# A change to a kernel

A Trainium2 kernel in Tile. Each change is traced through the code before it is run; then its result is given, and at the end why.

## The inputs

From the reference program:

~~~python
kernel_name = 'mk_sandwich_d1_jaxref_r4_7a4c79'
_drawn_inputs = setup_inputs
def setup_inputs(seed: int=0):
    np.random.seed(seed)
    _w = jnp.asarray
    def _L0_attn_setup():
        import jax, jax.numpy as jnp
        import numpy as np
        B, N, D = (8, 256, 256)
        H = 16
        HD = D // H
        key = jax.random.key(seed)
        ks = jax.random.split(key, 5)
        s = 0.02
        return {'x': jax.random.normal(ks[0], (B, N, D), dtype=jnp.float32), 'w_attn': jax.random.normal(ks[1], (D, 3 * D), dtype=jnp.float32) * s, 'b_attn': jnp.zeros((3 * D,), dtype=jnp.float32), 'w_proj': jax.random.normal(ks[2], (D, D), dtype=jnp.float32) * s, 'b_proj': jnp.zeros((D,), dtype=jnp.float32)}
    _L0_attn_in = _L0_attn_setup()
    def _L0_ffn_setup():
        import jax, jax.numpy as jnp
        import numpy as np
        D_IN, D_HID = (256, 1024)
        def _ternary(key, shape):
            return jax.random.randint(key, shape, -1, 2).astype(jnp.float32)
        def _tlin(x, w, s):
            return jnp.einsum('bsi,oi->bso', x, w) * s
        key = jax.random.key(seed)
        ks = jax.random.split(key, 12)
        inv = lambda fan: 1.0 / np.sqrt(fan).astype(np.float32)
        return {'x': jax.random.normal(ks[0], (4, 512, D_IN), dtype=jnp.float32), 'w1_w': _ternary(ks[1], (D_HID, D_IN)), 'w1_s': jax.random.uniform(ks[2], (D_HID,), dtype=jnp.float32) * inv(D_IN), 'w2_w': _ternary(ks[3], (D_HID, D_IN)), 'w2_s': jax.random.uniform(ks[4], (D_HID,), dtype=jnp.float32) * inv(D_IN), 'h1_w': _ternary(ks[5], (D_HID, D_HID)), 'h1_s': jax.random.uniform(ks[6], (D_HID,), dtype=jnp.float32) * inv(D_HID), 'h2_w': _ternary(ks[7], (D_HID, D_HID)), 'h2_s': jax.random.uniform(ks[8], (D_HID,), dtype=jnp.float32) * inv(D_HID), 'w3_w': _ternary(ks[9], (D_IN, D_HID)), 'w3_s': jax.random.uniform(ks[10], (D_IN,), dtype=jnp.float32) * inv(D_HID)}
    _L0_ffn_in = _L0_ffn_setup()
    _d = {'L0_attn_x': _L0_attn_in['x'], 'L0_attn_w_attn': _L0_attn_in['w_attn'], 'L0_attn_b_attn': _L0_attn_in['b_attn'], 'L0_attn_w_proj': _L0_attn_in['w_proj'], 'L0_attn_b_proj': _L0_attn_in['b_proj'], 'L0_ffn_w1_w': _L0_ffn_in['w1_w'], 'L0_ffn_w1_s': _L0_ffn_in['w1_s'], 'L0_ffn_w2_w': _L0_ffn_in['w2_w'], 'L0_ffn_w2_s': _L0_ffn_in['w2_s'], 'L0_ffn_h1_w': _L0_ffn_in['h1_w'], 'L0_ffn_h1_s': _L0_ffn_in['h1_s'], 'L0_ffn_h2_w': _L0_ffn_in['h2_w'], 'L0_ffn_h2_s': _L0_ffn_in['h2_s'], 'L0_ffn_w3_w': _L0_ffn_in['w3_w'], 'L0_ffn_w3_s': _L0_ffn_in['w3_s']}
    _x0 = _d['L0_attn_x']
    _d['L0_attn_x'] = jax.random.normal(jax.random.fold_in(jax.random.key(seed), 1), (1, 4096, 256), dtype=_x0.dtype)
    del _x0
    return _d
def setup_inputs(seed=0):
    import zlib
    import numpy as np
    out = dict(_drawn_inputs(seed))
    spreads = {'L0_attn_b_attn': (0.0, 0.1), 'L0_attn_b_proj': (0.0, 0.1)}
    factors = {}
    for name, (base, spread) in spreads.items():
        noise = np.random.default_rng([zlib.crc32(name.encode()), seed]).standard_normal(out[name].shape)
        drawn = base * np.exp(spread * noise) if base else spread * noise
        out[name] = jnp.asarray(drawn.astype(out[name].dtype))
    for name, factor in factors.items():
        out[name] = (out[name] * factor).astype(out[name].dtype)
    return out
~~~

## The kernel

This version passes the check below. Parts that the changes do not touch are left out, as marked.

~~~python
from collections import deque
from contextlib import ExitStack
from itertools import chain, cycle
import concourse.bass as bass
import concourse.tile as tile
from concourse import mybir
from concourse._compat import with_exitstack
from concourse.masks import make_identity
F32 = mybir.dt.float32
F32R = mybir.dt.float32r
AF = mybir.ActivationFunctionType
ALU = mybir.AluOpType
AX = mybir.AxisListType
PSUM = bass.MemoryType.PSUM
P = 128
QB = 512
NT = QB // P
# ... lines 18 to 23 stand in the diff
class Background:
    BESIDE, PE, ACT, HEAD = "beside", "pe", "act", "head"
# ... lines 26 to 31 stand in the diff
            self.beside()
            done = next(gen, False)
        return done
    def add(self, name, gen, size, products=0):
        self.work.append([name, gen, size, True, products])
    def run(self, job):
        job[2] = max(job[2] - 1, 0)
        job[4] -= job[3] == self.PE
        job[3] = self.piece(job[1])
        if job[3] is False:
            self.work.remove(job)
        return job[3] is not False
    def step(self):
        while self.work:
            if self.run(self.work[0]):
                return
    def pace(self, left):
        for _ in range(-(-sum(size for _, _, size, *_ in self.work) // left)):
            self.step()
    def beat(self, slack, places):
        crowded = sum(job[4] for job in self.work) > places
        acts = min(slack + 1, 3) if slack else int(crowded)
        clear = True
        for job in list(self.work):
            if job[3] == self.ACT:
                while acts and job[3] == self.ACT:
                    acts -= 1
                    self.run(job)
            elif job[3] == self.PE:
# ... lines 61 to 66 stand in the diff
    def finish(self, name=None):
        while self.work and (name is None or any(w[0] == name for w in self.work)):
            self.step()
@with_exitstack
def sandwich_kernel(
    ctx: ExitStack,
# ... lines 73 to 89 left out
):
    nc = tc.nc
    S, D = x.shape
    F = w1.shape[1]
    H = 16
    HD = D // H
    HW = 32
    VW = HD + 1
    G = H // 4
    NB = S // QB
    DC = D // P
    FC = F // P
    SCALE = HD ** -0.5
    const = ctx.enter_context(tc.tile_pool(name="const", bufs=1))
    lent = []
    xpool = ctx.enter_context(tc.tile_pool(name="xpool", bufs=3))
    scratch = ctx.enter_context(
        tc.tile_pool(name="scratch", bufs=1, space=bass.MemoryType.DRAM)
    )
    stat = ctx.enter_context(tc.tile_pool(name="stat", bufs=3))
    def rows(src, j):
        return src[j * QB : (j + 1) * QB, :].rearrange("(t p) d -> p t d", p=P)
# ... lines 112 to 114 left out
        return t
    x1 = [
        scratch.tile([QB, D], F32, tag=f"x1_{j}", name=f"x1_{j}") for j in range(NB)
# ... lines 118 to 130 stand in the diff
        for key, src in sources.items()
    }
    ident = const.tile([P, P], F32, tag="ident", name="ident")
    make_identity(nc, ident)
    nc.vector.tensor_reduce(
        other, ident.rearrange("p (h e) -> p e h", e=HW)[:, HD, :], AX.X, ALU.add
    )
    nc.vector.tensor_scalar(other, other, -1.0, 1.0, ALU.mult, ALU.add)
    neghalf = const.tile([P, NT], F32, tag="neghalf", name="neghalf")
# ... lines 140 to 177 left out
    pieces = ctx.enter_context(tc.tile_pool(name="pieces", bufs=1))
    def piece(tag, name, dtype=F32):
        return pieces.tile([P, QB], dtype, tag=tag, name=name)
# ... lines 181 to 186 left out
    for key, at in (("h1", 0), ("h2", FC)):
# ... lines 188 to 197 left out
    PREP, PROJECT, NORM = 26, 28, 12
    def project(j, room):
        last = j == NB - 1
# ... lines 201 to 203 left out
        heads = weighed[j].rearrange("g (h e) n -> (g h) e n", e=HW)
        nc.sync.dma_start(out=sums, in_=heads[:, HD, :].rearrange("h (a n) -> h a n", a=8))
        for _ in range(5 if 1 < j < NB - 1 else 3):
# ... lines 207 to 219 left out
        for _ in range(4):
# ... lines 221 to 228 left out
        for half in range(0, NT, 2):
# ... lines 230 to 259 left out
        if not last:
            for t in range(NT):
# ... lines 262 to 264 left out
                yield Background.ACT if t < NT - 1 else True
        rstd = (layernorm_rstd if last else rstd_of)(mv)
        for t in range(NT):
            (normalize if last else shift_and_scale)(
                y[:, t, :], y[:, t, :], mv, rstd, t, nc.gpsimd
            )
            nc.gpsimd.tensor_tensor(y[:, t, :], y[:, t, :], xj[:, t, :], ALU.add)
# ... lines 272 to 291 stand in the diff
            for _ in range(3):
                yield True
        else:
            xb[j] = early
        xj = xb[j]
        mv = stat.tile([P, NT, 2], F32, tag="mv", name=f"mvf_{j}")
        for t in range(NT):
            layernorm_stats(xj[:, t, :], mv, t)
            yield True
        rstd = layernorm_rstd(mv)
        xh = room.tokens(j)
        for t in range(NT):
            normalize(xh[:, t, :], xj[:, t, :], mv, rstd, t)
# ... lines 305 to 311 stand in the diff
                    pts[c][:, t * P : (t + 1) * P], xh[:, t, c * P : (c + 1) * P], ident
                )
        done(pts)
        yield True
    ALL_ENGINES = {
        mybir.EngineType.PE,
# ... lines 318 to 330 left out
    def attention(shared):
        xT0, W = [], {}
        if not shared:
            xb.clear()
            xb.update({j: load_block(j) for j in range(2)})
        with ExitStack() as actx:
            aw = actx.enter_context(tc.tile_pool(name="aw", bufs=1))
            kv = actx.enter_context(tc.tile_pool(name="kv", bufs=1))
            wk2 = actx.enter_context(tc.tile_pool(name="wk2", bufs=2))
# ... lines 340 to 357 stand in the diff
                    return [wk1.tile([P, DC, QB], F32, tag=t, name=f"{t}o_{j}") for t in ("o", "T")]
                def tokens(self, j):
                    return wk1.tile([P, NT, D], F32, tag="y", name=f"y_{j}")
            wqk = [piece(f"wqk{d}", f"wqk{d}") for d in range(DC)]
            for d in range(DC):
# ... lines 363 to 395 left out
                )
                return ones, identr, mask
            ones, identr, mask = (None,) * 3 if shared else constants()
# ... lines 399 to 405 stand in the diff
                for j in range(NB)
# ... lines 407 to 413 stand in the diff
                        ps,
                        lhsT=wqk[d][:, i * D + c * P : i * D + (c + 1) * P],
                        rhs=xTs[j][:, d, :],
                        start=(d == 0),
                        stop=(d == DC - 1),
# ... lines 419 to 447 left out
            def queries(j, g):
                qT[j, g] = [
                    load_rows(f"q{pr}", f"q{pr}_{j}_{g}", "q", j, 4 * g + 2 * pr) for pr in range(2)
                ]
            chunks = [(n, c) for n in range(G * NB) for c in range(n // G + 1)]
            RING = 2 * NB
            kT, asked = {}, [0]
            def keys(n, c):
                for pr in range(2):
                    kT[n, c, pr] = load_rows(
                        f"k{asked[0] % RING}_{pr}", f"k{n}_{c}_{pr}", "k", c, 4 * (n % G) + 2 * pr
# ... lines 459 to 465 stand in the diff
                        return
                    keys(*chunks[asked[0]])
                    if n >= 2 * G:
                        return
            xTs = {}
            def prep(j, engine=nc.gpsimd):
# ... lines 472 to 476 left out
                ahead = j < 2
# ... lines 478 to 506 left out
                lent.append(True)
                nc.scalar.copy(xT, ps)
                yield Background.PE
                for s in "kq":
                    for c in range(DC):
# ... lines 512 to 518 stand in the diff
                            nc.tensor.matmul(
                                ps[:, t, :],
                                lhsT=xT[:, c, (half + t) * P : (half + t + 1) * P],
                                rhs=wv[:, c, :],
                                start=(c == 0),
                                stop=(c == DC - 1),
                            )
                    lent.append(True)
                    nc.scalar.copy(
                        v_heads[:, half : half + 2, :, 0:HD],
                        ps.rearrange("p t (h d) -> p t h d", d=HD),
# ... lines 530 to 542 stand in the diff
                    mx = stat.tile([P, 4, NB], F32, tag="mx", name=f"mx_{j}_{g}_{t}")
                    for c in range(j + 1):
# ... lines 545 to 551 stand in the diff
                    self.diagonal = c == j
                def products(self):
                    j, g, t, c, pr = self.at
                    n = self.n
                    for i, ps in enumerate(self.ps.values()):
                        r = slice(i * P // 2, (i + 1) * P // 2)
                        nc.tensor.matmul(
                            ps[:, 0:n],
                            lhsT=qT[j, g][pr][r, t * P : (t + 1) * P],
                            rhs=kT[G * j + g, c, pr][r, 0:n],
                            start=True,
                            stop=True,
                        )
                def finish(self, hold=False):
                    j, g, t, c, pr = self.at
                    n = self.n
                    heads = list(self.ps.items())
                    if hold:
                        h, ps = heads.pop(0)
                        held = const.tile(
                            [P, QB], F32, tag=f"xT0{'hl'[c % 2]}", name=f"held_{j}_{g}_{t}_{c}"
# ... lines 573 to 580 stand in the diff
                                held[:, 0:n],
                                held[:, 0:n],
                                -3.0e38,
# ... lines 584 to 586 left out
                                accum_out=self.mx[:, h, c : c + 1],
# ... lines 588 to 606 left out
                    neg, mcol = self.neg, self.mcol
# ... lines 608 to 612 left out
                    high = stat.tile([P, NT, 4], F32R, tag="high", name=f"high_{j}_{g}")
                    nc.vector.tensor_copy(high, neg)
                    col = mcol.rearrange("p t (i pr e) -> p t pr i e", i=2, pr=2)
                    by_pair = [a.rearrange("p t (pr i) -> p t pr i", pr=2) for a in (neg, high)]
# ... lines 617 to 653 stand in the diff
                        nc.tensor.matmul(
                            ps[:, t * P : (t + 1) * P],
                            lhsT=self.mcol[:, t, :],
# ... lines 657 to 664 left out
            class ScoreUnit:
                def __init__(self, j, g, kt, pr, alone=False):
                    self.at = j, g, kt, pr
                    c, tt = divmod(kt, NT)
                    self.k = kT[G * j + g, c, pr][:, tt * P : (tt + 1) * P]
                    self.diagonal = c == j
                    self.q0 = tt * P if self.diagonal else 0
                    name = f"s_{j}_{g}_{kt}_{pr}"
                    if alone:
                        self.ps = [bank(f"{name}_{i}") for i in range(2)]
                    else:
                        both = ps_s.tile([P, 2, QB], F32, tag="s", name=name)
                        self.ps = [both[:, i, :] for i in range(2)]
                    self.sources = [p[:, None, :] for p in self.ps] if alone else [both]
                def products(self):
                    j, g, kt, pr = self.at
                    for m in range(1 if shared else 2):
                        for i in range(2):
                            r = slice(i * P // 2, (i + 1) * P // 2)
                            nc.tensor.matmul(
                                self.ps[i][:, self.q0 :],
                                lhsT=ones[pr][r, :] if m else self.k[r, :],
                                rhs=(mT[j, g] if m else qT[j, g][pr])[r, self.q0 :],
# ... lines 688 to 693 stand in the diff
                    e = ep.tile([P, 2, QB], F32, tag="e", name=f"e_{j}_{g}_{kt}_{pr}")
                    at = 0
                    for ps in self.sources:
                        n = ps.shape[1]
                        nc.scalar.activation(
# ... lines 699 to 705 stand in the diff
                        at = e[:, :, q0 : q0 + P]
                        nc.gpsimd.affine_select(
                            out=at,
                            in_=at,
                            compare_op=ALU.is_ge,
                            fill=0.0,
                            base=0,
                            pattern=[[0, 2], [1, P]],
                            channel_multiplier=-1,
                        )
                    return e
# ... lines 717 to 723 stand in the diff
                    if not self.queue or self.queue[0][0] > now:
# ... lines 725 to 730 stand in the diff
                        o = (4 * g + h) * VW
                        nc.tensor.matmul(
# ... lines 733 to 760 stand in the diff
            def halve_weights():
                places = [
                    (key, (slice(c * P, (c + 1) * P), slice(o, o + PW)))
                    for key, src in sources.items()
                    for c in range(src.shape[0] // P)
                    for o in range(0, src.shape[1], PW)
# ... lines 767 to 777 left out
                for n, (key, at) in enumerate(places):
# ... lines 779 to 783 left out
                    hi = wk2.tile([P, PW], F32R, tag="wh", name="wh")
                    nc.gpsimd.tensor_copy(hi, w)
                    nc.gpsimd.tensor_tensor(w, w, hi, ALU.subtract)
                    nc.gpsimd.tensor_scalar(w, w, 0.0, None, ALU.is_equal)
                    nc.gpsimd.tensor_tensor(fit, fit, w, ALU.mult)
# ... lines 789 to 803 stand in the diff
            def first_features(pts):
                xT0.extend(
                    const.tile([P, DC, QB], F32R, tag=f"xT0{p}", name=f"xT0{p}") for p in "hl"
                )
                for c in range(DC):
                    hi, lo = (t[:, c, :] for t in xT0)
                    nc.scalar.copy(hi, pts[c])
                    nc.vector.tensor_tensor(lo, pts[c], hi, ALU.subtract)
            items = [(j, g) for j in range(NB) for g in range(G)]
            count = [NT * (j + 1) for j, g in items]
            first = [sum(count[:n]) for n in range(len(items) + 1)]
            stream = (pair for item in items for pair in maxima(*item))
            rows_due = deque()
            def issue(unit, **how):
# ... lines 818 to 824 stand in the diff
                    rows_due.popleft()[1].to_rows()
            ahead, begun_pair, item = [], [], (0, 0)
            def unit_beside():
                j, g = item
                if not begun_pair and 1 <= j < NB - 1 and g < G - 1 and len(ahead) < NT:
                    begun_pair.extend(next(stream))
                    ahead.append(1)
                if begun_pair:
                    issue(MaxUnit(*begun_pair.pop(0)))
            values = Values()
            alone = cycle((False, False, True))
            issued = now = 0
# ... lines 837 to 845 left out
            nc.vector.tensor_tensor(bp, bp, ps, ALU.add)
            for j in range(2):
                work = prep(j, (nc.vector, nc.gpsimd)[j])
                while bg.piece(work) is not False:
                    pass
                if j == 0:
# ... lines 852 to 929 stand in the diff
            f1 = fctx.enter_context(tc.tile_pool(name="f1", bufs=1))
            f2 = fctx.enter_context(tc.tile_pool(name="f2", bufs=2))
            hp = fctx.enter_context(tc.tile_pool(name="hp", bufs=2 if halves else 3))
            ps_f = fctx.enter_context(tc.tile_pool(name="ps_f", bufs=6, space=PSUM))
            ps_t = fctx.enter_context(tc.tile_pool(name="ps_t", bufs=2, space=PSUM))
            fctx.enter_context(tc.manual_schedule(engines=ALL_ENGINES))
            def single(ap):
                return ap.bitcast(F32R) if halves else ap
# ... lines 938 to 943 stand in the diff
                    return [
                        t for i in range(parts, 3) for t in activations(DC, f"oi{i}_{parts}")
                    ]
# ... lines 947 to 952 left out
            room, bg = Room(), Background()
# ... lines 954 to 1031 left out
                    in_=y[:, ts, :],
                )
            for j in range(NB):
                xT = xTs[j]
# ... lines 1036 to 1043 stand in the diff
                    za, = linear("w1", [oc], xT, DC, f"za{parts}_{j}")
                    zb, = linear("w2", [oc], xT, DC, f"zb{parts}_{j}")
                    sl = f2.tile([P, QB], F32, tag="sl", name=f"sl{parts}_{j}_{oc}")
                    nc.scalar.activation(sl, za, AF.Silu, scale=s1[:, oc : oc + 1])
# ... lines 1048 to 1053 left out
                if j + 1 < NB:
                    norm = norm_block(j + 1, room, keep_features(j + 1), early)
# ... lines 1056 to 1091 left out
                for t, ps in chain(outputs(range(2), 2), *(outputs([t]) for t in range(2, NT))):
                    nc.vector.tensor_tensor(y[:, t, :], ps[:, 0:D], s3, ALU.mult)
                    layernorm_stats(y[:, t, :], mv, t)
                    if j == NB - 1:
                        one = slice(t, t + 1)
                        due.append((j, y, mv, one, layernorm_rstd(mv[:, one, :])))
                        while len(due) > (t < NT - 1):
                            leave(*due.pop(0))
# ... lines 1100 to 1111 stand in the diff
    import numpy as np
    import concourse.bacc as bacc
    from concourse.bass_utils import run_bass_kernel_spmd
# ... lines 1115 to 1129 left out
    args = [
        nc.dram_tensor(k, v.shape, mybir.dt.from_np(v.dtype), kind="ExternalInput").ap()
# ... lines 1132 to 1138 left out
~~~

## The check

Each version is built for the chip and then run in the instruction-level simulator with its race detector on. The run must end, and the outputs must be finite and agree with the reference within bounds. A version can fail by a data race, a semaphore race, a deadlock, NaN or inf, wrong values, a read of memory that it has not written, or a refusal by the build. The simulator fills memory that was never written with NaN and refuses most reads of bytes that still belong to an earlier tile. Tile gives a tile its slot at its first write; tiles of one tag take their slots in the order in which the code first writes them, while other ready work may be reordered; a deadlock over slots is found when the kernel is built.

## Change 1, to the kernel above

~~~diff
--- before.py
+++ after.py
@@ -18,6 +18,7 @@
 NEG = -1.0e30
 EPS = 1e-5
 LEAST = 2.0**-12
+RISE = 24.0
 LAG = 2
 EARLY = 2
 LEAD = 3
@@ -26,6 +27,7 @@
     def __init__(self, beside=lambda: None):
         self.work = deque()
         self.beside = beside
+        self.at = 0
     def piece(self, gen):
         done = next(gen, False)
         while done == self.BESIDE:
@@ -61,6 +63,21 @@
                 if clear and (slack or crowded):
                     self.run(job)
                     slack = crowded = 0
+            elif clear or job[3] != self.HEAD:
+                self.run(job)
+            clear = clear and not job[4]
+    def even(self, every):
+        self.at = (self.at + 1) % every
+        pe, act, clear = not self.at, True, True
+        for job in list(self.work):
+            if job[3] == self.ACT:
+                if act:
+                    act = False
+                    self.run(job)
+            elif job[3] == self.PE:
+                if clear and pe:
+                    pe = False
+                    self.run(job)
             elif clear or job[3] != self.HEAD:
                 self.run(job)
             clear = clear and not job[4]
@@ -118,13 +135,11 @@
     ]
     xb = {j: load_block(j) for j in range(2)}
     flag = ctx.enter_context(tc.tile_pool(name="flag", bufs=1)).tile(
-        [1, 1], mybir.dt.int32, tag="flag", name="flag"
+        [1, 2], mybir.dt.int32, tag="flag", name="flag"
     )
-    least, other, close = (ctx.enter_context(tc.tile_pool(name=n, bufs=1)).tile([P, m], F32, tag=n, name=n) for n, m in (("least", G * NB), ("other", 1), ("close", 1)))
-    distant = ctx.enter_context(tc.tile_pool(name="distant", bufs=1)).tile(
-        [1, 1], mybir.dt.int32, tag="distant", name="distant"
-    )
-    lows = scratch.tile([1, P], F32, tag="lows", name="lows")
+    checks = ctx.enter_context(tc.tile_pool(name="checks", bufs=1))
+    least = checks.tile([P, G * NB], F32, tag="least", name="least")
+    other = checks.tile([P, 1], F32, tag="other", name="other")
     sources = {"w1": w1, "w2": w2, "h1": h1, "h2": h2, "w3": w3}
     rounded = {
         key: scratch.tile(list(src.shape), F32, tag=f"r_{key}", name=f"r_{key}")
@@ -272,20 +287,6 @@
             yield True
         nc.sync.dma_start(out=rows(x1[j], 0), in_=y)
         yield True
-    def tell_distant():
-        nc.vector.tensor_reduce(close, least, AX.X, ALU.min)
-        nc.vector.tensor_scalar(close, close, LEAST, None, ALU.is_ge)
-        nc.vector.tensor_tensor(close, close, other, ALU.max)
-        yield True
-        nc.sync.dma_start(out=lows.rearrange("o p -> p o"), in_=close)
-        row = const.tile([1, P], F32, tag="row", name="row")
-        nc.sync.dma_start(out=row, in_=lows)
-        for _ in range(4):
-            yield True
-        total = stat.tile([1, 1], F32, tag="total", name="total")
-        nc.vector.tensor_reduce(total, row, AX.X, ALU.add)
-        nc.vector.tensor_scalar(distant, total, float(P), None, ALU.is_lt)
-        yield True
     def norm_block(j, room, done, early=None):
         if early is None:
             xb[j] = load_block(0, x1[j])
@@ -305,7 +306,7 @@
         yield True
         if early is not None:
             yield True
-        pts = [room.bank(f"ptf_{j}_{c}") for c in range(DC)]
+        pts = room.banks(f"ptf_{j}")
         for c in range(DC):
             for t in range(NT):
                 nc.tensor.transpose(
@@ -340,18 +341,27 @@
             wk1 = actx.enter_context(tc.tile_pool(name="wk1", bufs=1))
             qp = actx.enter_context(tc.tile_pool(name="qp", bufs=3))
             if shared:
-                top = actx.enter_context(tc.tile_pool(name="top", bufs=3))
+                top = actx.enter_context(tc.tile_pool(name="top", bufs=2))
             ep = actx.enter_context(tc.tile_pool(name="ep", bufs=5))
-            ps_s = actx.enter_context(tc.tile_pool(name="ps_s", bufs=2, space=PSUM))
+            ps_s = actx.enter_context(
+                tc.tile_pool(name="ps_s", bufs=3 if shared else 2, space=PSUM)
+            )
             ps_av = actx.enter_context(tc.tile_pool(name="ps_av", bufs=1, space=PSUM))
-            ps_m = actx.enter_context(tc.tile_pool(name="ps_m", bufs=3, space=PSUM))
+            ps_m = actx.enter_context(
+                tc.tile_pool(name="ps_m", bufs=1 if shared else 3, space=PSUM)
+            )
             def bank(name):
                 return ps_m.tile([P, 512], F32, tag="m", name=name)
             def two_banks(name):
                 return ps_s.tile([P, 2, QB], F32, tag="s", name=name)
             class Room:
                 def bank(self, name):
-                    return two_banks(name)[:, 0, :]
+                    return bank(name) if shared else two_banks(name)[:, 0, :]
+                def banks(self, name):
+                    if shared:
+                        both = two_banks(name)
+                        return [both[:, c, :] for c in range(DC)]
+                    return [self.bank(f"{name}_{c}") for c in range(DC)]
                 def block(self, j):
                     return xpool.tile([P, NT, D], F32, tag="x", name=f"x{j}")
                 def features(self, j):
@@ -399,7 +409,6 @@
             nc.scalar.dma_start(out=wp, in_=w_proj.rearrange("(c p) f -> p c f", p=P))
             nc.scalar.dma_start(out=bp, in_=b_proj.partition_broadcast(P))
             vb, qT, mT, shifts = [], {}, {}, {}
-            lead, WAIT = (4, 6) if shared else (LEAD, 4)
             halves_of = {
                 (s, j): scratch.tile([H, 2, 2, HD, QB], F32, tag=f"{s}_{j}", name=f"{s}_{j}")
                 for s in "kq"
@@ -407,7 +416,7 @@
             }
             def features(j, s, c, engine):
                 i = "qk".index(s)
-                ps = two_banks(f"p{s}_{j}_{c}")[:, 0, :]
+                ps = room.bank(f"p{s}_{j}_{c}")
                 for d in range(DC):
                     yield Background.BESIDE
                     nc.tensor.matmul(
@@ -459,7 +468,7 @@
                     )
                 asked[0] += 1
             def ask(n, kt):
-                while asked[0] < len(chunks) and chunks[asked[0]][0] <= n + 2:
+                while asked[0] < len(chunks) and chunks[asked[0]][0] <= n + (1 if shared else 2):
                     if asked[0] >= RING and chunks[asked[0] - RING] >= (n, (kt - 1) // NT):
                         return
                     if n >= 2 * G and kt % 2:
@@ -512,7 +521,7 @@
                         yield from features(j, s, c, engine)
                         yield Background.PE
                 for half in range(0, NT, 2):
-                    ps = two_banks(f"pv_{j}_{half}")[:, 0, :].rearrange("p (t f) -> p t f", t=2)
+                    ps = room.bank(f"pv_{j}_{half}").rearrange("p (t f) -> p t f", t=2)
                     for t in range(2):
                         yield Background.BESIDE
                         for c in range(DC):
@@ -530,13 +539,6 @@
                     )
                     yield Background.PE if half < NT - 2 else True
             def maxima(j, g):
-                if shared:
-                    mx = top.tile([P, 4 * NT * NB], F32, tag="mx_all", name=f"mx_{j}_{g}")
-                    for t in range(NT):
-                        for c in range(j + 1):
-                            n = QB if c < j else (t + 1) * P
-                            yield [(j, g, t, c, pr, n, mx) for pr in (1, 0)]
-                    return
                 mcol = mcols[g % 2]
                 neg = stat.tile([P, NT, 4], F32, tag="neg", name=f"neg_{j}_{g}")
                 for t in range(NT):
@@ -545,7 +547,7 @@
                         n = QB if c < j else (t + 1) * P
                         yield [(j, g, t, c, pr, n, mx, neg, mcol) for pr in (1, 0)]
             class MaxUnit:
-                def __init__(self, j, g, t, c, pr, n, mx, neg=None, mcol=None):
+                def __init__(self, j, g, t, c, pr, n, mx, neg, mcol):
                     self.at = j, g, t, c, pr
                     self.n, self.mx, self.neg, self.mcol = n, mx, neg, mcol
                     self.ps = {h: bank(f"pm_{j}_{g}_{t}_{c}_{h}") for h in (2 * pr, 2 * pr + 1)}
@@ -573,8 +575,6 @@
                         )
                         nc.scalar.copy(held[:, 0:n], ps[:, 0:n])
                         heads.append((h, held))
-                    if shared:
-                        return self.overall(heads, held if hold else None)
                     for h, ps in heads:
                         if not self.diagonal and hold and ps is held:
                             nc.vector.tensor_scalar(
@@ -617,37 +617,7 @@
                     nc.vector.tensor_copy(col[:, :, :, :, 0], by_pair[1])
                     nc.vector.tensor_tensor(col[:, :, :, :, 1], *by_pair, ALU.subtract)
                     return True
-                def overall(self, heads, held):
-                    j, g, t, c, pr = self.at
-                    mx, n = self.mx, self.n
-                    for h, ps in heads:
-                        at = 4 * (t * (j + 1) + c) + h
-                        if ps is held:
-                            nc.vector.tensor_scalar(
-                                ps[:, 0:n],
-                                ps[:, 0:n],
-                                -3.0e38,
-                                None,
-                                ALU.max,
-                                ALU.max,
-                                accum_out=mx[:, at : at + 1],
-                            )
-                        else:
-                            nc.vector.tensor_reduce(mx[:, at : at + 1], ps[:, 0:n], AX.X, ALU.max)
-                    if not (pr == 0 and self.diagonal and t == NT - 1):
-                        return False
-                    col = stat.tile([P, 1], F32, tag="col", name=f"col_{j}_{g}")
-                    nc.vector.tensor_reduce(col, mx[:, 0 : 4 * NT * (j + 1)], AX.X, ALU.max)
-                    nc.sync.dma_start(out=highest[j * G + g, :, None], in_=col)
-                    self.all = top.tile([P, P], F32, tag="all", name=f"all_{j}_{g}")
-                    nc.sync.dma_start(out=self.all, in_=highest[j * G + g].partition_broadcast(P))
-                    return True
                 def to_rows(self):
-                    if shared:
-                        j, g = self.at[:2]
-                        shift = shifts[j, g] = stat.tile([P, 1], F32, tag="shift", name=f"shift_{j}_{g}")
-                        nc.vector.tensor_reduce(shift, self.all, AX.X, ALU.max, negate=True)
-                        return
                     j, g = self.at[:2]
                     ps = two_banks(f"pmt_{j}_{g}")[:, 0, :]
                     for t in range(NT):
@@ -688,6 +658,14 @@
                                 start=(m == 0),
                                 stop=(shared or m == 1),
                             )
+                def maximum(self):
+                    both, out = self.sources[0], next(columns)
+                    if self.q0:
+                        nc.vector.tensor_reduce(out, both[:, :, self.q0 :], AX.XY, ALU.max)
+                    else:
+                        nc.vector.tensor_reduce(
+                            out, both.rearrange("p a n -> p (a n)"), AX.X, ALU.max
+                        )
                 def finish(self):
                     j, g, kt, pr = self.at
                     q0 = self.q0
@@ -699,7 +677,7 @@
                             e[:, at : at + n, q0:],
                             ps[:, :, q0:],
                             AF.Exp,
-                            **({"bias": shifts[j, g]} if shared else {}),
+                            **({"bias": shifts[j]} if shared else {}),
                         )
                         at += n
                     if self.diagonal:
@@ -717,7 +695,7 @@
             class Values:
                 def __init__(self):
                     self.queue = deque()
-                    self.av = None
+                    self.av = self.part = self.again = None
                 def add(self, j, g, kt, q0, es, now):
                     self.queue.append((now + LAG, j, g, kt, q0, es))
                 def step(self, now):
@@ -725,6 +703,7 @@
                         return
                     _, j, g, kt, q0, es = self.queue.popleft()
                     last = NT * (j + 1) - 1
+                    settled = shared and (j, g) == items[-1] and kt == NT * j - 1
                     if self.av is None:
                         self.av = ps_av.tile([P, QB], F32, tag="av", name=f"av_{j}_{g}")
                     for h in range(4):
@@ -733,28 +712,44 @@
                             self.av[h * HW : (h + 1) * HW, q0:],
                             lhsT=vb[kt // NT][:, kt % NT, o : o + HW],
                             rhs=es[h // 2][:, h % 2, q0:],
-                            start=(kt == 0),
-                            stop=(kt == last),
+                            start=(kt == 0 or kt == self.again),
+                            stop=(kt == last or settled),
                         )
+                    if settled:
+                        self.part = wk1.tile([P, QB], F32, tag="av_sb", name=f"part_{j}_{g}")
+                        nc.vector.tensor_copy(self.part, self.av)
+                        self.av, self.again = bank(f"av_{j}_{g}_rest"), kt + 1
+                        nc.vector.tensor_reduce(least[:, -1:], self.part, AX.X, ALU.min)
+                        nc.vector.tensor_reduce(close, least, AX.X, ALU.min)
+                        nc.vector.tensor_scalar(close, close, LEAST, None, ALU.is_ge)
+                        nc.vector.tensor_tensor(close, close, other, ALU.max)
                     if kt == last:
-                        av_sb = wk1.tile([P, QB], F32, tag="av_sb", name=f"av_sb_{j}_{g}")
-                        lent.append(True)
-                        nc.scalar.copy(av_sb, self.av)
+                        if self.part is None:
+                            av_sb = wk1.tile([P, QB], F32, tag="av_sb", name=f"av_sb_{j}_{g}")
+                            lent.append(True)
+                            nc.scalar.copy(av_sb, self.av)
+                        else:
+                            av_sb = self.part
+                            nc.vector.tensor_tensor(av_sb, av_sb, self.av, ALU.add)
                         self.av = None
                         nc.sync.dma_start(out=weighed[j][g], in_=av_sb)
-                        if shared:
+                        if shared and (j, g) != items[-1]:
                             at = j * G + g
                             nc.vector.tensor_reduce(
                                 least[:, at : at + 1], av_sb, AX.X, ALU.min
                             )
                         if g == G - 1 and j < NB - 1:
                             bg.add(("project", j), project(j, room), PROJECT, 2)
-            if shared:
-                highest = scratch.tile([G * NB, P], F32, tag="highest", name="highest")
-            else:
+            if not shared:
                 mcols = [aw.tile([P, NT, P], F32R, tag=f"mcol{i}", name=f"mcol{i}") for i in range(2)]
                 for mcol in mcols:
                     nc.gpsimd.memset(mcol.bitcast(F32), 0.0)
+            if shared:
+                run, within, close = (
+                    aw.tile([P, n], F32, tag=tag, name=tag)
+                    for n, tag in ((2, "run"), (NB, "within"), (1, "close"))
+                )
+                nc.gpsimd.memset(run, -3.0e38)
             PW = 256
             fit = aw.tile([P, PW], F32, tag="fit", name="fit")
             nc.gpsimd.memset(fit, 1.0)
@@ -789,15 +784,32 @@
                     done.append((key, at, hi))
                     yield True
                 store()
-            def count_low():
-                col = stat.tile([P, 1], F32, tag="col", name="col")
-                nc.vector.tensor_reduce(col, fit, AX.X, ALU.add)
-                ps = two_banks("pcol")[:, 0, :]
-                nc.tensor.transpose(ps[0:1, 0:P], col, ident)
-                total = stat.tile([1, 1], F32, tag="total", name="total")
-                nc.vector.tensor_reduce(total, ps[0:1, 0:P], AX.X, ALU.add)
-                nc.vector.tensor_scalar(flag, total, float(P * PW), None, ALU.is_lt)
-            bg = Background(lambda: unit_beside())
+            def rise_of(at, cols, name):
+                rise = stat.tile([P, cols.shape[1]], F32, tag="rise", name=name)
+                nc.vector.tensor_scalar(
+                    rise, cols, shifts[at], RISE, ALU.add, ALU.is_le
+                )
+                nc.vector.tensor_reduce(within[:, at : at + 1], rise, AX.X, ALU.min)
+            def next_shift(j):
+                nc.vector.tensor_reduce(run[:, 1:2], mxs[j][:, 0 : 6 * NT * (j + 1)], AX.X, ALU.max)
+                nc.vector.tensor_reduce(run[:, 0:1], run, AX.X, ALU.max)
+                spread(run[:, 0:1], j + 1)
+            def spread(col, j):
+                ps = bank(f"pshift_{j}")[:, 0:P]
+                nc.tensor.matmul(
+                    ps, lhsT=col.to_broadcast([P, P]), rhs=ident, start=True, stop=True
+                )
+                shifts[j] = aw.tile([P, 1], F32, tag=f"shift{j}", name=f"shift{j}")
+                nc.vector.tensor_reduce(shifts[j], ps, AX.X, ALU.max, negate=True)
+            def count_unfit():
+                good = stat.tile([P, 2], F32, tag="good", name="good")
+                nc.vector.tensor_reduce(good[:, 0:1], fit, AX.X, ALU.min)
+                nc.vector.tensor_reduce(good[:, 1:2], within, AX.X, ALU.min)
+                nc.vector.tensor_tensor(good[:, 1:2], good[:, 1:2], close, ALU.mult)
+                ps = two_banks("pgood")[0:1, 0, 0:2]
+                nc.tensor.matmul(ps, lhsT=neghalf[:, 0:1], rhs=good, start=True, stop=True)
+                nc.vector.tensor_scalar(flag, ps, -0.5 * P, None, ALU.is_gt)
+            bg = Background((lambda: None) if shared else (lambda: unit_beside()))
             halving = halve_weights()
             actx.enter_context(tc.manual_schedule(engines=ALL_ENGINES))
             room = Room()
@@ -818,7 +830,7 @@
                 unit.products()
                 done = unit.finish(**how)
                 if done is True:
-                    rows_due.append((now + WAIT, unit))
+                    rows_due.append((now + 4, unit))
                 return done
             def rows_of(limit):
                 while rows_due and rows_due[0][0] <= limit:
@@ -852,78 +864,113 @@
                     for n in range(2):
                         queries(*items[n])
                         keys(*chunks[n])
-            while issued < first[1] + lead:
-                for args in next(stream):
-                    issue(MaxUnit(*args))
-                issued += 1
-            rows_of(now + WAIT)
-            for n, (j, g) in enumerate(items):
-                if n + 2 < len(items):
-                    queries(*items[n + 2])
-                if g == G - 1 and j < EARLY:
-                    bg.finish(("prep", j + 2))
-                if g == 1 and j > EARLY:
+            mxs = {}
+            for n, (j, g) in enumerate(items) if shared else ():
+                if n + 1 < len(items) and items[n + 1] not in qT:
+                    queries(*items[n + 1])
+                if g == 0:
+                    mxs[j] = top.tile([P, 2 * G * NT * (j + 1)], F32, tag="mx", name=f"mx_{j}")
+                    columns = iter(mxs[j][:, i : i + 1] for i in range(2 * G * NT * (j + 1)))
+                if g == 2 and j + 1 < NB:
                     bg.finish(("prep", j + 1))
-                if shared and (j, g) == (NB - 2, 1):
+                if (j, g) == (NB - 2, 2):
                     for key in ("w1", "w2"):
                         W[key] = weight_pieces(key, TAGS[key])
                         load_pieces(rounded[key], W[key])
                 if (j, g) == (NB - 1, G - 2):
-                    for _ in halving if shared else ():
+                    for _ in halving:
                         pass
                     bg.add(("norm", 0), norm_block(0, room, first_features), NORM)
-                if shared and (j, g) == (NB - 1, G - 1):
+                if (j, g) == (NB - 1, G - 1):
                     W["h1"] = weight_pieces("h1", TAGS["h1"])
                     load_pieces(rounded["h1"], W["h1"])
-                item = j, g
-                if g == G - 1:
-                    issued += len(ahead)
-                    ahead.clear()
-                begun = issued
-                goal = min(first[min(n + 2, len(items))] + lead, first[-1])
                 for kt in range(count[n]):
                     ask(n, kt)
-                    if (g, kt) == (0, 2) and j + 2 < NB:
-                        bg.add(("prep", j + 2), prep(j + 2), PREP, 7)
-                    due = begun + (goal - begun) * (kt + 1) // count[n] - issued
-                    if shared and goal == first[-1]:
-                        due = min(begun + kt + 1, goal) - issued
-                    pairs = [next(stream) for _ in range(due)]
-                    issued += due
-                    es = []
-                    if pairs:
-                        unit = MaxUnit(*pairs[0][0])
-                        issue(unit, hold=not (lent or xT0) and unit.n > QB // 2 and kt <= NT * j)
-                        lent.clear()
-                    es = [
-                        issue(ScoreUnit(j, g, kt, pr, not pairs and next(alone)))
-                        for pr in range(2)
-                    ]
-                    if pairs:
-                        issue(MaxUnit(*pairs[0][1]))
+                    if (g, kt) == (0, 2) and 0 < j < NB - 1:
+                        bg.add(("prep", j + 1), prep(j + 1), PREP, 7)
+                    if (g, kt) == (0, 3) and j:
+                        rise_of(j - 1, mxs[j - 1], f"rise_{j}")
+                    units = [ScoreUnit(j, g, kt, pr) for pr in range(2)]
+                    for unit in units:
+                        unit.products()
+                        unit.maximum()
+                        if n or kt:
+                            es = [*es[-1:], unit.finish()]
+                    if not n and not kt:
+                        nc.vector.tensor_reduce(run[:, 0:1], mxs[0][:, 0:2], AX.X, ALU.max)
+                        spread(run[:, 0:1], 0)
+                        es = [unit.finish() for unit in units]
                     values.step(now + 1)
-                    for pair in pairs[1:]:
-                        for args in pair:
-                            issue(MaxUnit(*args))
                     now += 2
                     values.add(j, g, kt, max(kt - NT * j, 0) * P, es, now - 1)
-                    rows_of(now)
-                    if j < EARLY:
-                        bg.pace(count[n] - kt + count[n] * max(G - 2 - g, 0))
-                    else:
-                        past = max(kt - NT * j, 0)
-                        bg.beat(past, (NT - 1) * (G + 1 - g) - past)
-                    if shared and j > 0 and kt % 4 == 2 and kt < NT * j:
+                    bg.even(j + 1)
+                    if j > 0 and kt % 4 == 2 and kt < NT * j:
                         next(halving, None)
-                rows_of(now + 2)
-                if shared and n == len(items) - 2:
-                    count_low()
+                if g == G - 2 and j + 1 < NB:
+                    next_shift(j)
+            if shared:
+                rise_of(NB - 1, mxs[NB - 1], "rise_last")
+                values.step(now)
+                now += 1
+                count_unfit()
+            if not shared:
+                while issued < first[1] + LEAD:
+                    for args in next(stream):
+                        issue(MaxUnit(*args))
+                    issued += 1
+                rows_of(now + 4)
+                for n, (j, g) in enumerate(items):
+                    if n + 2 < len(items):
+                        queries(*items[n + 2])
+                    if g == G - 1 and j < EARLY:
+                        bg.finish(("prep", j + 2))
+                    if g == 1 and j > EARLY:
+                        bg.finish(("prep", j + 1))
+                    if (j, g) == (NB - 1, G - 2):
+                        bg.add(("norm", 0), norm_block(0, room, first_features), NORM)
+                    item = j, g
+                    if g == G - 1:
+                        issued += len(ahead)
+                        ahead.clear()
+                    begun = issued
+                    goal = min(first[min(n + 2, len(items))] + LEAD, first[-1])
+                    for kt in range(count[n]):
+                        ask(n, kt)
+                        if (g, kt) == (0, 2) and j + 2 < NB:
+                            bg.add(("prep", j + 2), prep(j + 2), PREP, 7)
+                        due = begun + (goal - begun) * (kt + 1) // count[n] - issued
+                        pairs = [next(stream) for _ in range(due)]
+                        issued += due
+                        if pairs:
+                            unit = MaxUnit(*pairs[0][0])
+                            hold = not (lent or xT0) and unit.n > QB // 2 and kt <= NT * j
+                            issue(unit, hold=hold)
+                            lent.clear()
+                        es = [
+                            issue(ScoreUnit(j, g, kt, pr, not pairs and next(alone)))
+                            for pr in range(2)
+                        ]
+                        if pairs:
+                            issue(MaxUnit(*pairs[0][1]))
+                        values.step(now + 1)
+                        for pair in pairs[1:]:
+                            for args in pair:
+                                issue(MaxUnit(*args))
+                        now += 2
+                        values.add(j, g, kt, max(kt - NT * j, 0) * P, es, now - 1)
+                        rows_of(now)
+                        if j < EARLY:
+                            bg.pace(count[n] - kt + count[n] * max(G - 2 - g, 0))
+                        else:
+                            past = max(kt - NT * j, 0)
+                            bg.beat(past, (NT - 1) * (G + 1 - g) - past)
+                    rows_of(now + 2)
             while values.queue:
                 values.step(now)
                 now += 1
             bg.finish()
         return xT0, W
-    def feed_forward(halves, xT0, W, tell=False):
+    def feed_forward(halves, xT0, W):
         parts = 2 if halves else 1
         with ExitStack() as fctx:
             fw = fctx.enter_context(tc.tile_pool(name="fw", bufs=1))
@@ -938,6 +985,8 @@
             class Room:
                 def bank(self, name):
                     return ps_t.tile([P, QB], F32, tag="t", name=f"{name}_{parts}")
+                def banks(self, name):
+                    return [self.bank(f"{name}_{c}") for c in range(DC)]
                 def block(self, j):
                     return f1.tile([P, NT, D], F32, tag="yf", name=f"x{j}_{parts}")
                 def features(self, j):
@@ -1036,8 +1085,6 @@
                 ha = activations(FC, f"ha{parts}_{j}")
                 if j + 1 < NB:
                     early = load_block(0, x1[j + 1])
-                if j == 0 and tell:
-                    bg.add("distant", tell_distant(), 8)
                 if j == 1:
                     bg.add("project", project(NB - 1, room), PROJECT)
                 for oc in range(FC):
@@ -1100,12 +1147,11 @@
                 if j < NB - 1:
                     leave(j, y, mv, slice(0, NT), layernorm_rstd(mv))
     ahead = attention(True)
-    low = nc.values_load(flag, min_val=0, max_val=1)
+    low, far = (nc.values_load(flag[:, i : i + 1], min_val=0, max_val=1) for i in range(2))
     with tc.If(low < 1) as either:
-        feed_forward(True, *ahead, True)
+        feed_forward(True, *ahead)
     with either.Else():
-        feed_forward(False, *ahead, True)
-    far = nc.values_load(distant, min_val=0, max_val=1)
+        feed_forward(False, *ahead)
     with tc.If(far > 0):
         feed_forward(False, *attention(False))
 def kernel(**inputs):
~~~

### Trace

1. Hunks in order.
 - `RISE`; `Background.at`, `even`: pacing state only.
 - `flag` becomes [1, 2]; `distant` and `lows` go; `close` moves; `tell_distant` goes.
 - `room.banks` for the norm transposes.
 - Pools when shared: `top` 2 slots, `ps_s` 3 x 2 banks, `ps_m` 1 bank. `room.bank` gives tag `m`.
 - `ask` horizon n+1; shared branches of `maxima`, `MaxUnit` and `to_rows` go.
 - `ScoreUnit.maximum`; bias `shifts[j]`.
 - `Values`: a partial sum `part` and a second accumulator.
 - `run`, `within`, `close`; `rise_of`, `next_shift`, `spread`, `count_unfit`.
 - The main loop splits into shared and non-shared forms; both flags load before the first `If`.

2. PSUM total. Shared: 3·2 + 1 + 1 = 8 banks. Not shared: 2·2 + 1 + 3 = 8. The Trainium skill's PSUM page gives 8 banks per partition, so both fit exactly.

3. Score tiles. NB = 8, G = 4, NT = 4. At n=0, kt=0 both units write `s` slots 0 and 1, `maximum` fills `mxs[0]` columns 0 and 1, a reduce sets `run[:, 0:1]`, and `spread` uses bank `m`. Only then does `unit.finish()` read `shifts[0]`. At kt=1, `[*es[-1:], unit.finish()]` gives [old1, new0], then [new0, new1]: the right pair. At most four `e` tiles live, against `bufs=5`. DVE and ScalarE both read one score bank; Tile orders same-bank accesses of two engines, so no collision is left open.

4. Does `maximum` write all that is read later? Block j makes 2·G·NT·(j+1) columns: 4 groups x 4(j+1) key tiles x 2 pairs, one `next(columns)` each. `next_shift(j)` runs after g=2 and reads 6·NT·(j+1), exactly three groups. `rise_of(j - 1, ...)` runs at (j, 0, kt=3), after every column of j−1. The lazy generator looks up `j`, but is replaced at each g=0 before the next `maximum`, so the late binding is harmless.

5. Are two `top` slots enough? `mx_2` is first written at (2,0,0), and `mx_0` was last read at (1,0,3). At the end, `mx_7` needs `mx_5`, last read at (6,0,3). Both releases precede the write in issue order.

6. `spread`: out[m,n] = Σk col[k]·ident[k,n] = col[n] for every m; the negated maximum over n is −max over partitions. `run` is memset and column 0 is overwritten at n=0, so no unwritten value enters. `next_shift(j)` writes `run[:, 1:2]` and then folds both columns into column 0. `shift{j}` tags are distinct, and shift j+1 exists after (j,2), before (j+1,0).

7. Can the single `m` bank close a cycle on an in-order PE queue? A holder would have to stay unevacuated while another writer queues ahead of the scores that ScalarE needs. The value projection yields only `BESIDE` between its matmuls and `nc.scalar.copy`, and `piece` continues through `BESIDE` in the same call. Prep and project overlap in `work`, but `clear = clear and not job[4]` keeps prep's PE pieces behind project's two products, and `even` lets through one PE piece per j+1 calls. `next_shift` follows `bg.finish(("prep", j + 1))` at g=2, which runs the earlier project to its end first. The tails of `features` and the PE pieces of `project` are left out; the printed lines show no cycle.

8. The second accumulator also takes `m`, from kt=28 to 31 of item (7,3). Who else could want it? No prep is added for j=7; `project(6)` was added in (7,0) and has about 96 calls of `even` behind it, against size 28 with two PE waits of up to 8. `norm` uses `banks`, which is `two_banks` when shared. `count_unfit` uses `two_banks` too. Nothing printed asks for `m` while it is held.

9. Accumulation there: at kt=27 `settled` stops the group over q0=0, DVE copies all of `av` to `part`, and `again` = 28. At kt=28 q0 = 0, so `start` covers all 512 columns in each head's quadrant. Tiles 29 to 31 add at q0 = 128, 256 and 384. At kt=31 `part + av` is the full sum. Earlier items have `again` None, and kt=0 starts them.

10. Is `close` written before `count_unfit`? A value entry is due one step after it is queued, so kt=27 is consumed at iteration 28. `least[:, 30]` comes from item (7,2), consumed at (7,3,0); column 31 comes from `part`. All 32 columns exist. The later `values.step(now)` finds kt=31 due at now+1 and returns, harmlessly; the final `while` consumes it after `now += 1`.

11. Flag arithmetic: `good` holds 0 or 1, `within` has columns 0 to 6 from the loop and 7 from `rise_last`. If `neghalf` holds −0.5, as its name and the threshold −0.5·P say (its fill is left out), all good gives −64, and `> -64` is 0. One failure gives −63.5 and 1. Column 0 chooses the halves, column 1 the fallback. `other` still exempts rows that are not sums. With 0.02 weights the scores are small, far from RISE = 24, and sums stay well above 2^-12, so the shared path's result stands.

12. Later preps: queries and keys for (j+1,0) are asked at (j,3) or earlier only when n+1 permits, after prep j+1 ends at (j,2). For j=0, prep 1 ran before the loop. Ring: asking a chunk of item 31 reuses one of item 29 while item 30 runs, free by then. `w1` and `w2` load after prep 7 as before, now at g=2; by then `halving` has had 60 turns or more, against 16 pieces of those two.

13. Space: `rise` adds 3·1 KiB to `stat`; `top` falls from 3·(512+512) to 2·1024 bytes; `row` saves 512. Net growth is near 2 KiB, and the total cannot be formed from printed lines. Operands: the two-bank DVE reads and the step-0 stationary operand are within what the Trainium skill's advanced details and TensorE pages describe, as far as they say.

14. Non-shared path: WAIT 4 and LEAD are kept, `room.bank` is the old view, and `settled` is false, so `close` is never looked up there.

15. Forecast: no printed line leads to a failure. The riskiest new access is the `m` bank held by `av_..._rest`; nothing printed asks for `m` while it is held. Residual doubt lies in space and in unseen pieces of `project` and `features`.

Verdict before the run: it passes the check (chance of passing: 77 in 100).

### Result

The version passed the check. It also gave the right result on a Trainium2 chip.

## Why change 1 passed

A near version deadlocked:

~~~text
DeadlockException: Deadlock detected!
Tile w1_0_0_8513 (needed by I-8517, InstDMACopy from kernel.py::206) is waiting for a slot of tag 'wqk0' of pool 'pieces' (bufs=1); all of that tag's slots are held by wqk0_160.
Tile s_6_1_15_1_8888 (needed by I-8894, InstMatmult from kernel.py::654) is waiting for a slot of tag 's' of pool 'ps_s' (bufs=3); all of that tag's slots are held by s_6_1_14_0_8863, s_6_1_14_1_8864, s_6_1_15_0_8887.
If the tiles on a line above must be live at the same time, raise bufs= for their tag or give some of them another tag.
  line 1181, in kernel: with tile.TileContext(nc) as tc:
~~~

From that version to this one:

~~~diff
--- before.py
+++ after.py
@@ -874,5 +874,5 @@
                 if g == 2 and j + 1 < NB:
                     bg.finish(("prep", j + 1))
-                if (j, g) == (NB - 2, 1):
+                if (j, g) == (NB - 2, 2):
                     for key in ("w1", "w2"):
                         W[key] = weight_pieces(key, TAGS[key])
~~~

The fragile place is the first write of `w1`'s pieces. The message shows that `w1_0_0_8513` needs the `wqk0` slot of `pieces` (bufs=1), which holds the q/k projection weights. That slot frees only after its last reader, the `features` matmuls (`lhsT=wqk[d][...]`) of `prep(7)`. In this version `bg.finish(("prep", j + 1))` under `g == 2` drains that prep at j = 6. The next statement, `if (j, g) == (NB - 2, 2):`, then issues the load, so all readers precede it.

The near version tests `(NB - 2, 1)`, one item before the drain. Prep 7 was still unfinished there, so under `manual_schedule` the DMA I-8517 came ahead of readers it waits for. The message's second line has I-8894 waiting for an `s` slot at item (6,1), key tile 15. The remaining prep matmuls likely stand behind I-8894 on the PE. How the blocked load holds back the reads that free those slots is not printed: the score tiles up to key tile 13 of that item had already given up their slots, so the exps do not simply follow the load in one queue.

The earlier kernel loaded at `(NB - 2, 1)` safely because its drain stood at `g == 1 and j > EARLY`. The rule, from the message and the code: with one slot, every reader of the old tile must be issued before the new tile's first write, unless it can run while that write waits.

The trace in hindsight. The forecast was right. Step 12 decided it: "`w1` and `w2` load after prep 7 as before, now at g=2" is the order that the near version broke. The step did not say why the order matters: it names neither `wqk0` nor the single slot of `pieces`, and step 15 put the main risk on the `m` bank. No step's argument is false, but step 13's "near 2 KiB" is loose: its own figures, 3 KiB less 1 KiB less 512 bytes, net to 1.5 KiB. The result settles the doubts left on space and on the unprinted pieces of `project` and `features`, for this build. Steps 7, 8 and 13 rested partly on left-out lines, and step 11 on the name of `neghalf` for its value.

To carry over. When a drain of background work moves to a later item, check every tile that reuses a single-slot tag which that work still reads: unless those reads can run while its first write waits, move that write behind the drain too, or raise `bufs=` for the tag or give the tile another tag.
